# A change to a kernel

A Trainium2 kernel in raw Bass for eight cores. Each change is traced through the code before it is run; then its result is given, and at the end why.

## The inputs

From the reference program:

~~~python
kernel_name = 'mk_seq_postln_d1_jaxref_2048_4ccf0b'
~~~

The reference program's inputs, by name, type and shape, before any split over the cores:

~~~text
L0_attn_hidden_states: float32 [1, 8192, 2048]
L0_attn_wq: float32 [2048, 2048]
L0_attn_bq: float32 [2048]
L0_attn_wk: float32 [2048, 2048]
L0_attn_bk: float32 [2048]
L0_attn_wv: float32 [2048, 2048]
L0_attn_bv: float32 [2048]
L0_attn_wo: float32 [2048, 2048]
L0_attn_bo: float32 [2048]
L0_ffn_w_up: float32 [4096, 2048]
L0_ffn_w_down: float32 [2048, 4096]
~~~

## The kernel

This version passes the check below. Parts that the changes do not touch are left out, as marked.

~~~python
import math
import contextlib
import numpy as np
import concourse.bass as bass
import concourse.mybir as mybir
from concourse.ap import AP
from concourse.bass_utils import run_bass_kernel_spmd
F32 = mybir.dt.float32
BF16 = mybir.dt.bfloat16
F16 = mybir.dt.float16
F8 = mybir.dt.float8e4
AX = mybir.AluOpType
ACT = mybir.ActivationFunctionType
AXL = mybir.AxisListType
S, D, DF = 8192, 2048, 4096
NH, NCORES = 16, 8
T, NT = 1024, 8
# ... lines 18 to 20 left out
NCH, NFCH = 16, 32
# ... lines 22 to 25 left out
EPS = 1e-5
# ... lines 27 to 41 left out
ITEMS = _items()
SPLITS = [i for i in ITEMS if i[0] in "ktxv"] + _outs() + [("m", 0), ("z", 7)]
class Sig:
    def __init__(self, sem, name, marks):
        self.sem, self.name, self.n = sem, name, 0
        self.marks, self.seen = marks, {}
    def up(self, inst, key=None, by=1):
        inst.then_inc(self.sem, by)
        self.n += by
        if key is not None:
            self.seen[key] = self.n
        return inst
    def dma(self, inst, key=None):
        return self.up(inst, key, 16)
# ... lines 56 to 62 left out
def _order(c):
    own = np.arange(c * T, c * T + T)
# ... lines 65 to 67 left out
def _stage(inputs):
    def arr(name):
        return np.asarray(inputs["L0_" + name], np.float32)
    x = np.ascontiguousarray(arr("attn_hidden_states").reshape(S, D))
    h128, h4 = _hadamard(128), _hadamard(4)
    hh4 = np.zeros((128, 4 * 512), dtype=np.float32)
# ... lines 74 to 77 left out
    shared = {
        "wq": np.ascontiguousarray(arr("attn_wq")),
        "wk_t": np.ascontiguousarray(arr("attn_wk").T),
        "wv": np.ascontiguousarray(arr("attn_wv")),
        "wo": np.ascontiguousarray(arr("attn_wo")),
# ... lines 83 to 90 stand in the diff
        "bo": arr("attn_bo").reshape(1, D),
        "hh4": hh4,
        "ident": np.eye(128, dtype=np.float32),
    }
    xpad = np.concatenate([x, np.zeros((KW * NWIN, D), np.float32)])
    maps, orders = [], []
    for c in range(NCORES):
        t0 = c * T
        q0 = -(-t0 // 10) * 10
        nq = -(-(t0 + T) // 10) - q0 // 10
        xw = np.ascontiguousarray(xpad[q0:q0 + KW * NWIN])
        mask = np.zeros((128, 2, KW + 1), np.float32)
# ... lines 103 to 130 left out
def apx(view, off_elems, dims):
    return AP(view.tensor, view.offset + off_elems,
              [list(view.ap[0])] + [list(d) for d in dims])
def rows(view, n, off_elems, dims):
    return AP(view.tensor, view.offset + off_elems,
              [[view.ap[0][0], n]] + [list(d) for d in dims])
def build_program(marks):
# ... lines 138 to 140 left out
    def scratch(name, shape, dt):
        return nc.dram_tensor(name, shape, dt, kind="Internal").ap()
    x_far = din("x_far", [NXC, 128, XC])
    x_own = din("x_own", [T, D])
# ... lines 145 to 151 left out
    wup_d = din("wup", [NFCH, 128, D])
    wdn_d = din("wdn", [NFCH, 128, D])
    bq_d = din("bq_t", [128, NH])
    bk_d = din("bk_t", [128, NH])
    bv_d = din("bv_t", [128, NH])
    bo_d = din("bo", [1, D])
    mask_d = din("mask", [128, 2 * (KW + 1)])
    hh4_d = din("hh4", [128, 4 * 512])
# ... lines 160 to 168 stand in the diff
        def sig(name):
            s = Sig(ent(nc.semaphore(name)), name, marks)
            sigs.append(s)
            return s
        mem = ent(nc.sbuf_tensor("mem", [128, 53184], F32))
        pb = [ent(nc.psum_tensor(f"pb{i}", [128, 512], F32)) for i in range(8)]
        def at(off, cols, dt=F32):
            n = cols * {F32: 4, BF16: 2, F16: 2, F8: 1}[dt] // 4
            v = mem.ap()[:, off // 4: off // 4 + n]
            return v if dt == F32 else v.bitcast(dt)
# ... lines 179 to 197 left out
        xq = at(73728, NCH * T, BF16)
# ... lines 199 to 213 left out
        def stat(n):
            v = stats[:, st_n[0]:st_n[0] + n]
            st_n[0] += n
            return v
        wabs = stat(64)
        smax, ssum, sem_, sdinv, sa = (stat(NWIN) for _ in range(5))
        csv = stat(NH)
        xp, xo_s = stat(NXC), stat(NWIN * NCH)
        xtot, xown = stat(NCH), stat(NCH)
        wtot, wscale, winv, wtmp = (stat(2) for _ in range(4))
# ... lines 224 to 255 stand in the diff
        d_bp, d_m = sig("d_bp"), sig("d_m")
# ... lines 257 to 271 stand in the diff
        v_z, a_z, p_z = sig("v_z"), sig("a_z"), sig("p_z")
        v_f, a_f, p_f = sig("v_f"), sig("a_f"), sig("p_f")
        v_y, a_y, p_y = sig("v_y"), sig("a_y"), sig("p_y")
# ... lines 275 to 291 left out
        def blocks_at(n):
            out = []
            for lag, odd in ((5, 0), (8, 1)):
                m = n - lag
                if m >= 0 and m % 4 == 0 and m // 4 < 32:
                    out.append((2 * (m // 32) + odd, m // 4 % 8))
# ... lines 298 to 310 stand in the diff
                hb[use] = 3 + len(hb) % 3
        def sync_prog(sp):
            d_q.dma(sp.dma_start(out=xqt[:, :], in_=xo_d[NT - 1]), "all")
            d_c.dma(sp.dma_start(out=ident[:, :], in_=ident_d), "id")
            d_c.dma(sp.dma_start(out=bqt[:, :], in_=bq_d))
            d_c.dma(sp.dma_start(out=bkt[:, :], in_=bk_d))
            d_c.dma(sp.dma_start(out=bvt[:, :], in_=bv_d))
            d_c.dma(sp.dma_start(out=mask[:, :], in_=mask_d), "all")
            weights = {"q": wq_d, "k": wk_d, "v": wv_d, "o": wo_d}
            for i, (kind, n) in enumerate(ITEMS):
                if i >= 3:
                    last = ITEMS[i - 3]
                    if last[0] == "q":
                        sp.wait_ge(p_at.sem, p_at[last])
                    else:
                        sp.wait_ge(v_s.sem, v_s[last])
# ... lines 327 to 342 left out
                if kind == "o" and n >= 2 and n % 2 == 0:
# ... lines 344 to 346 left out
                    d_f[t % 2].dma(sp.dma_start(out=xts[t % 2][:, :],
                                                in_=xo_d[t]), ("f", t))
            sp.wait_ge(v_at.sem, v_at["band"])
            d_bp.dma(sp.dma_start(out=band_park, in_=band[:, :]), "all")
            for n in range(NFCH, NUP):
                fc = n % NFCH
                sp.wait_ge(p_f.sem, p_f["up", n - 4])
                if n < NFCH + 4:
                    for j in range(n - 4, NFCH):
# ... lines 356 to 422 stand in the diff
                if j >= NXS:
# ... lines 424 to 438 stand in the diff
                if r is None and s >= 32:
                    gp.wait_ge(p_z.sem, p_z[("z", 7), 3])
# ... lines 441 to 452 stand in the diff
            def claim(b):
                if b in seen_by:
                    s, key = seen_by[b]
                    te.wait_ge(s.sem, s[key])
            te.wait_ge(d_q.sem, d_q["all"])
            for cc in range(NCH):
                te.wait_ge(d_w[cc % 3].sem, d_w[cc % 3]["q", cc])
                for ns in range(4):
                    mm = te.matmul(
                        pb[ns][0:NQ, :], xqt[:, cc * 128:cc * 128 + NQ],
                        wsl[cc % 3][:, ns * 512:(ns + 1) * 512],
                        start=(cc == 0), stop=(cc == NCH - 1))
                p.up(mm, ("q", cc))
            te.wait_ge(d_c.sem, d_c["all"])
            te.wait_ge(v_at.sem, v_at["q"])
            for h in range(NH):
                mm = te.transpose(
# ... lines 470 to 473 left out
            for h in range(NH):
                if h % 4 == 0:
                    te.wait_ge(v_at.sem, v_at["qt", h // 4])
                mm = te.matmul(
# ... lines 478 to 493 left out
            for h in range(NH):
                te.wait_ge(v_s.sem, v_s["k", h])
                wh = halves(("k", h))
                for k in range(4):
                    b = (4 + h * 4 + k) % 8
                    claim(b)
                    for j in range(4):
                        c0 = (4 * k + j) * 128
                        mm = three(
# ... lines 503 to 528 left out
            def probs(bi):
                w0, nb = SBATCH[bi]
                te.wait_ge(v_at.sem, v_at["E", bi])
                for w in range(w0, w0 + nb):
# ... lines 533 to 535 left out
                    mm = te.transpose(
# ... lines 537 to 541 left out
            def mix(w):
# ... lines 543 to 545 left out
                for k in range(4):
                    b = mb(w, k)
                    claim(b)
                    for j in range(4):
                        c0 = (4 * k + j) * 128
                        mm = three(
# ... lines 552 to 580 left out
            for cc in range(NCH):
                te.wait_ge(v_s.sem, v_s["v", cc])
                wh = halves(("v", cc))
                for h in range(NH):
                    mm = three(
# ... lines 586 to 596 left out
            def out_proj(h):
# ... lines 598 to 600 left out
                for ns in range(4):
                    mm = three(
# ... lines 603 to 608 left out
            def had(it):
                te.wait_ge(v_s.sem, v_s[it])
                if it == ("f", 0):
                    te.wait_ge(d_hh.sem, d_hh["all"])
                for g in range(4):
                    claim(g)
                    for j in range(4):
                        for src in halves(it):
                            c0 = (4 * g + j) * 128
                            mm = te.matmul(
# ... lines 619 to 625 left out
            def flip_band():
                te.wait_ge(v_at.sem, v_at["band"])
                for k in range(4):
                    for j in range(4):
                        cc = 4 * k + j
                        mm = te.transpose(
# ... lines 632 to 635 left out
            def flipq(t):
                te.wait_ge(v_z.sem, v_z["q", t])
                for k in range(2):
# ... lines 639 to 641 left out
                    for j in range(8):
                        cc = 8 * k + j
                        mm = te.transpose(
# ... lines 645 to 669 left out
            te.wait_ge(a_z.sem, a_z["xq", NT - 1, 1])
            for b in range(8):
                claim(b)
            def up_proj(n):
                q = n // NFCH
                b = n % 3
                claim(b)
                if n < NFCH:
                    te.wait_ge(a_w.sem, a_w["sgn", 0, n])
                else:
                    te.wait_ge(d_up[n % 4].sem, d_up[n % 4][n])
# ... lines 681 to 690 stand in the diff
                n0 = t // 2 * NFCH + 4 * g
                te.wait_ge(v_f.sem, v_f["lo", n0 + 3])
                for j in range(4):
                    for ts in range(2):
                        src = (h2h if ts == 0 else h2l)[(n0 + j) % 12]
                        mm = te.matmul(
# ... lines 697 to 699 left out
                p.up(mm, ("h", t, g))
                seen_by[b] = ((a_f, ("g", t, g)) if g < 4
                              else (v_f, ("s1", t, g)))
            def flip2(t, k, b):
                claim(b)
                if k == 0:
                    te.wait_ge(v_f.sem, v_f["q", t])
                out = pb[b].ap().bitcast(F16)
                for j in range(8):
                    fc = 8 * k + j
                    mm = te.transpose(out[:, j * 128:(j + 1) * 128],
                                      hq16[:, fc * 128:(fc + 1) * 128],
                                      ident16[:, :])
                p.up(mm, ("t", t, k))
                seen_by[b] = (a_f, ("hq", t) if k == 3 else ("hqk", t, k))
            def wsum_dn():
                claim(7)
                te.wait_ge(v_w.sem, v_w["sum", 1])
# ... lines 718 to 764 stand in the diff
            v_at.up(ve.memset(negr[:, :], -RND), "consts")
            v = v_at
            def low(dst, src, it):
                ve.wait_ge(a_s.sem, a_s[it])
                v_s.up(ve.scalar_tensor_tensor(
                    dst, src, 1.0, halves(it)[0][0:dst.shape[0],
                                                 0:dst.shape[1]],
                    AX.bypass, AX.subtract), it)
# ... lines 773 to 780 left out
            ve.wait_ge(d_c.sem, d_c["all"])
# ... lines 782 to 981 left out
            def wsum(m):
                ve.wait_ge(a_w.sem, a_w["abs", m, 31])
# ... lines 984 to 992 left out
            def wround(m, j):
                s = 32 + 64 * m + j
                ve.wait_ge(d_ws[slot(s)].sem, d_ws[slot(s)][s])
                v_w.up(ve.tensor_scalar(
                    wst[slot(s)][:, :], wst[slot(s)][:, :], winv[:, m:m + 1], RND,
                    AX.mult, AX.add), ("rnd", m, j))
# ... lines 999 to 1047 left out
            def var(t):
                c = slice(t, t + 1)
                ve.wait_ge(a_z.sem, a_z["st", t])
                v.up(ve.tensor_scalar(zvar[:, c], zsq[:, c], 1.0 / (D * D),
                                      EPS, AX.mult, AX.add), ("var", t))
            def newton(v, sd, var_, r, sg, key):
                ve.wait_ge(sg.sem, sg[key])
                ve.wait_ge(v.sem, v.n)
                v.up(ve.reciprocal(r, sd))
                ve.wait_ge(v.sem, v.n)
                v.up(ve.tensor_tensor(r, var_, r, AX.mult))
                ve.wait_ge(v.sem, v.n)
                v.up(ve.tensor_tensor(r, r, sd, AX.add))
                ve.wait_ge(v.sem, v.n)
                v.up(ve.tensor_scalar(sd, r, 0.5, None, AX.mult))
                ve.wait_ge(v.sem, v.n)
                v.up(ve.reciprocal(r, sd))
            def quant(t):
# ... lines 1066 to 1075 left out
                if t >= 2:
                    ve.wait_ge(p_z.sem, p_z["xq", t - 2, 1])
# ... lines 1078 to 1096 left out
            ve.wait_ge(d_bo.sem, d_bo["all"])
# ... lines 1098 to 1105 left out
            ve.wait_ge(d_bp.sem, d_bp["all"])
# ... lines 1107 to 1124 left out
            v.up(ve.tensor_scalar(hk[:, :], hk[:, :], wscale[:, 0:1], C1,
                                  AX.mult, AX.mult))
            ve.wait_ge(v.sem, v.n)
            v.up(ve.scalar_tensor_tensor(hk[:, :], hk[:, :], C2, hk[:, :],
                                         AX.mult, AX.mult))
            ve.wait_ge(v.sem, v.n)
            v.up(ve.reciprocal(hlow[:, :], hk[:, :]))
            v.up(ve.tensor_tensor(hksd[:, :], hk[:, :], zsd[:, :], AX.mult))
            ve.wait_ge(v.sem, v.n)
            v.up(ve.tensor_scalar(hlow[:, :], hlow[:, :], EPS, None, AX.mult))
# ... lines 1135 to 1145 stand in the diff
                v.up(ve.scalar_tensor_tensor(
                    h2l[n % 12][:, :], pf[n % 2][:, :], 1.0,
                    h2h[n % 12][:, :], AX.bypass, AX.subtract), ("lo", n))
            def first(t, g):
# ... lines 1150 to 1153 left out
                ve.wait_ge(a_f.sem, a_f["g", t, i])
                ve.wait_ge(p_f.sem, p_f["h", t, g])
                v.up(ve.tensor_tensor(gc, ga, pb[b][:, :], AX.subtract))
# ... lines 1157 to 1159 left out
            def piece(t, k):
# ... lines 1161 to 1184 left out
                elif k == 10:
# ... lines 1186 to 1189 left out
                    v.up(ve.tensor_scalar(tmp[:, 8:9], tmp[:, 8:9],
                                          hlow[:, c], 1.0 / 127.0, AX.max,
                                          AX.mult))
                    ve.wait_ge(v.sem, v.n)
                    v.up(ve.reciprocal(tmp[:, 13:14], tmp[:, 8:9]))
                    v.up(ve.tensor_tensor(o2s[:, c], tmp[:, 8:9],
                                          hksd[:, c], AX.mult))
                else:
                    ve.wait_ge(v.sem, v.n)
                    if t >= 1:
                        ve.wait_ge(p_f.sem, p_f["t", t - 1, 3])
                    o = (k - 11) * 2048
                    v.up(ve.tensor_scalar(
# ... lines 1203 to 1209 stand in the diff
                if 1 <= n <= NUP:
                    split(n - 1)
                for t, g in (blocks_at(n - 1) if n >= 1 else []):
                    if g >= 4:
                        first(t, g)
                if q >= 1 and 3 <= s < 16:
                    piece(2 * (q - 1), s - 3)
                if q >= 1 and 17 <= s < 30:
# ... lines 1218 to 1271 stand in the diff
                for j in range(lo, min(hi, NXC)):
                    se.wait_ge(d_x[j % NXS].sem, d_x[j % NXS][j])
                    a_x.up(se.activation(
                        xsl[j % NXS][:, :], xsl[j % NXS][:, :], ACT.Identity,
                        accum_out=xp[:, j:j + 1]), j)
# ... lines 1277 to 1357 left out
            def wabsum(m, j):
                s = 64 * m + j
                se.wait_ge(d_ws[slot(s)].sem, d_ws[slot(s)][s])
                a_w.up(se.activation(
                    wst[slot(s)][:, :], wst[slot(s)][:, :], ACT.Abs,
                    accum_out=wabs[:, 32 * m + j:32 * m + j + 1]),
# ... lines 1364 to 1374 left out
            def wsign(m, j):
                s = 32 + 64 * m + j
                se.wait_ge(v_w.sem, v_w["rnd", m, j])
                if m == 0:
                    out = ups[j % 4]
                    if j >= 4:
# ... lines 1381 to 1389 stand in the diff
            se.wait_ge(v_at.sem, v_at["consts"])
            for h in range(NH):
                se.wait_ge(v_at.sem, v_at["cx", h] if h < NH - 1
                           else v_at["cx"])
                c = slice(h * 128, (h + 1) * 128)
                a.up(se.activation(chi[:, c], ctxt[:, c], ACT.Identity,
# ... lines 1396 to 1415 left out
            def query_high():
                se.wait_ge(v_z.sem, v_z["z7", 3])
                a_s.up(se.activation(halves(("z", 7))[0][:, :],
                                     slot_of(("f", 7))[:, :], ACT.Copy),
                       ("z", 7))
            def moments(t):
                se.wait_ge(v_z.sem, v_z["fz", t])
                a.up(se.activation(dump[:, :], fx[t][:, :], ACT.Square,
                                   accum_out=zsq[:, t:t + 1]), ("st", t))
            def root(t):
                se.wait_ge(v_z.sem, v_z["var", t])
                a.up(se.activation(zsd[:, t:t + 1], zvar[:, t:t + 1],
                                   ACT.Sqrt), ("sd", t))
            def ints(t):
# ... lines 1430 to 1436 stand in the diff
            high(("o", 0))
            high(("o", 1))
            for j in range(7):
                if j >= 1:
# ... lines 1441 to 1463 left out
            for t in range(3, NT):
# ... lines 1465 to 1468 left out
            sums(NFCH)
            ints(NT - 1)
            se.wait_ge(p_z.sem, p_z[("z", 7), 3])
# ... lines 1472 to 1490 stand in the diff
                se.wait_ge(p_f.sem, p_f["h", t, g])
# ... lines 1492 to 1548 stand in the diff
        block.tensor(tensor_prog)
        block.vector(vector_prog)
        block.scalar(scalar_prog)
    return nc, {(s.name, k): n for s in sigs for k, n in s.seen.items()}
def kernel(**inputs):
    maps, orders = _stage(inputs)
    _, counts = build_program({})
    nc, _ = build_program(counts)
    res = run_bass_kernel_spmd(nc, maps, core_ids=list(range(NCORES)))
    out = np.empty((S, D), np.float32)
# ... lines 1559 to 1561 left out
~~~

## The check

Each version is built for the chip and then run in the instruction-level simulator with its race detector on. The run must end, and the outputs must be finite and agree with the reference within bounds. A version can fail by a data race, a semaphore race, a deadlock, NaN or inf, wrong values, a read of memory that it has not written, or a refusal by the build. The simulator fills memory that was never written with NaN and refuses most reads of bytes that still belong to an earlier tile.

## Change 1, to the kernel above

~~~diff
--- before.py
+++ after.py
@@ -83,8 +83,9 @@
         "wup": np.ascontiguousarray(
             arr("ffn_w_up").reshape(NFCH, 128, NCH, 128)
             .transpose(0, 3, 2, 1).reshape(NFCH, 128, D)),
-        "wdn": np.ascontiguousarray(arr("ffn_w_down").T)
-        .reshape(NFCH, 128, D),
+        "wdn": np.ascontiguousarray(
+            arr("ffn_w_down").T.reshape(8, 4, 128, 4, 512)
+            .transpose(3, 0, 2, 1, 4).reshape(NFCH, 128, D)),
         "bq_t": np.ascontiguousarray(arr("attn_bq").reshape(NH, 128).T),
         "bk_t": np.ascontiguousarray(arr("attn_bk").reshape(NH, 128).T),
         "bv_t": np.ascontiguousarray(arr("attn_bv").reshape(NH, 128).T),
@@ -160,9 +161,7 @@
     ident_d = din("ident", [128, 128])
     y_out = nc.dram_tensor("y_out", [T, D], F32, kind="ExternalOutput").ap()
     wup_park = scratch("wup_park", [NFCH, 128, D // 2], BF16)
-    wdn_park = scratch("wdn_park", [NFCH, 128, D // 2], BF16)
     band_park = scratch("band_park", [128, D], F32)
-    hq_park = scratch("hq_park", [NT, 128, DF], BF16)
     sigs = []
     with contextlib.ExitStack() as stk:
         ent = stk.enter_context
@@ -224,32 +223,30 @@
         zmx, zsq, zvar, zsd, zmax, zlow = (stat(NT) for _ in range(6))
         zr, hk, hlow, hksd = (stat(NT) for _ in range(4))
         tmp = stat(16)
-        ysum, ysq = stat(NT), stat(NT)
+        ysum, ysq, ysum2, ysq2 = (stat(NT) for _ in range(4))
         o2s = stat(NT)
         negr = stat(1)
         gb = [at(16384 * i, DF) for i in range(3)]
         wk1 = at(49152, DF)
         hq16 = at(65536, DF, F16)
         wk2 = at(106496, DF)
-        hqst = at(122880, DF, BF16)
-        w8 = [at(131072 + 2048 * i, D, F8) for i in range(2)]
-        w8b = [at(131072 + 2048 * i, D // 2, BF16) for i in range(2)]
         ups = [at(135168 + 2048 * i, D, F8) for i in range(4)]
         upsb = [at(135168 + 2048 * i, D // 2, BF16) for i in range(4)]
-        rf = [at(143360 + 1024 * i, 256) for i in range(2)]
         pf = [at(145408 + 1024 * i, 256) for i in range(2)]
-        wst = [at(o, D) for o in (155648, 163840, 147456, 184448)]
+        wst = [at(o, D) for o in (155648, 163840, 147456)]
         h2h = [at(172032 + 512 * i, 256, BF16) for i in range(12)]
         h2l = [at(178176 + 512 * i, 256, BF16) for i in range(12)]
-        dn_off = [147456 + 2048 * i for i in range(12)] + \
-            [131072 + 2048 * i for i in range(6)] + \
-            [73728 + 2048 * i for i in range(14)]
-        dns = [at(o, D, F8) for o in dn_off]
-        dnsb = [at(o, D // 2, BF16) for o in dn_off]
-        hql = [at(32768 + 8192 * i, DF, BF16) for i in range(2)]
-        zls = [at(172032 + 8192 * i, D) for i in range(2)]
-        mrow = at(188416, D)
-        dump2 = [at(106496 + 4096 * i, D, BF16) for i in range(2)]
+        hq = [at(o, DF, BF16) for o in (73728, 81920, 122880, 90112, 32768,
+                                        98304, 40960, 49152)]
+        dn_off = [[131072, 133120, 143360, 184448, 186496, 188544, 190592,
+                   192640],
+                  [194688, 196736, 180224, 182272, 145408, 65536, 67584,
+                   69632]]
+        dns = [[at(o, D, F8) for o in d] for d in dn_off]
+        ys = [at(o, D) for o in (172032, 0, 8192, 16384, 24576, 57344,
+                                 106496, 114688)]
+        mrow = at(135168, D)
+        dump2 = at(135168, 1536, BF16)
         d_c, d_q, d_bo = sig("d_c"), sig("d_q"), sig("d_bo")
         d_w = [sig(f"d_w{i}") for i in range(3)]
         d_f = [sig(f"d_f{i}") for i in range(2)]
@@ -257,15 +254,10 @@
         d_hh = sig("d_hh")
         d_x = [sig(f"d_x{i}") for i in range(NXS)]
         d_ws = [sig(f"d_ws{i}") for i in range(4)]
-        d_wp = [sig(f"d_wp{i}") for i in range(2)]
         d_pk = [sig(f"d_pk{i}") for i in range(4)]
         d_up = [sig(f"d_up{i}") for i in range(4)]
-        d_hs = sig("d_hs")
-        d_dn = sig("d_dn")
-        d_dn2, d_dn3 = sig("d_dn2"), sig("d_dn3")
-        d_hl = [sig(f"d_hl{i}") for i in range(2)]
-        d_zl = [sig(f"d_zl{i}") for i in range(2)]
-        d_y = [sig(f"d_y{i}") for i in range(2)]
+        d_xo = [sig(f"d_xo{i}") for i in range(NT)]
+        d_y = sig("d_y")
         v_at, a_at, p_at = sig("v_at"), sig("a_at"), sig("p_at")
         a_x, a_s, v_s = sig("a_x"), sig("a_s"), sig("v_s")
         v_w, a_w, p_w = sig("v_w"), sig("a_w"), sig("p_w")
@@ -298,13 +290,21 @@
             return out
         NUP = 4 * NFCH
         def slot(s):
-            return s % 2 if s < 32 else s % 4
+            return s % 2 if s < 32 else s % 3
         def before(s):
             return max((r for r in range(s) if slot(r) == slot(s)),
                        default=None)
-        sum_at = {32 + j * 3 // 2: j for j in range(NFCH)}
-        rnd_at = {88 + j * 5 // 4: j for j in range(NFCH)}
+        sum_at = {32 + 2 * j: j for j in range(NFCH)}
+        rnd_at = {100 + j * 5 // 2: j for j in range(10)}
         sgn_at = {n + 2: j for n, j in rnd_at.items()}
+        def flips_at(n):
+            q, s = n // 32, n % 32
+            out = []
+            if 1 <= q <= 4 and 22 <= s < 26:
+                out.append((2 * (q - 1), s - 22))
+            if 2 <= q <= 5 and s < 4:
+                out.append((2 * (q - 2) + 1, s))
+            return out
         hb = {}
         for n in range(NUP + 9):
             for use in blocks_at(n):
@@ -356,67 +356,30 @@
                         sp.wait_ge(d_pk[j % 4].sem, d_pk[j % 4][j])
                 d_up[n % 4].dma(sp.dma_start(out=upsb[n % 4][:, :],
                                              in_=wup_park[fc]), n)
-                if n >= 32 and n % 32 == 25:
-                    tl = 2 * (n // 32 - 1)
-                    sp.wait_ge(a_f.sem, a_f["hq", tl])
-                    d_hs.dma(sp.dma_start(out=hq_park[tl], in_=hqst[:, :]),
-                             tl)
-                if n >= 64 and n % 32 == 6:
-                    tl = 2 * (n // 32 - 2) + 1
-                    sp.wait_ge(a_f.sem, a_f["hq", tl])
-                    d_hs.dma(sp.dma_start(out=hq_park[tl], in_=hqst[:, :]),
-                             tl)
-            for fc in range(14):
-                if fc < 2:
-                    sp.wait_ge(d_wp[fc].sem, d_wp[fc][30 + fc])
-                d_dn.dma(sp.dma_start(out=dnsb[fc][:, :], in_=wdn_park[fc]),
-                         "lo")
-            sp.wait_ge(d_hs.sem, d_hs[4])
-            sp.wait_ge(v_f.sem, v_f["s2", 5])
-            for t in range(2):
-                d_hl[t].dma(sp.dma_start(out=hql[t][:, :], in_=hq_park[t]), t)
+            def own(t):
+                d_xo[t].dma(sp.dma_start(
+                    out=ys[t][:, :], in_=x_own[t * 128:(t + 1) * 128, :]), t)
             sp.wait_ge(p_f.sem, p_f["up", NUP - 1])
-            for fc in range(14, 32):
-                (d_dn2 if fc < 24 else d_dn3).dma(sp.dma_start(
-                    out=dnsb[fc][:, :], in_=wdn_park[fc]),
-                    "a" if fc < 24 else "all")
-            sp.wait_ge(a_f.sem, a_f["hq", 5])
-            d_hs.dma(sp.dma_start(out=hq_park[5], in_=hqst[:, :]), 5)
-            sp.wait_ge(p_f.sem, p_f["h", 7, 7])
-            for t in range(2):
-                d_zl[t].dma(sp.dma_start(out=zls[t][:, :],
-                                         in_=x_own[t * 128:t * 128 + 128, :]),
-                            t)
             sp.wait_ge(d_bp.sem, d_bp["all"])
             d_m.dma(sp.dma_start(out=mrow[:, :],
                                  in_=bcast_rows(band_park[127:128, :], 128)),
                     "mean")
+            sp.wait_ge(p_f.sem, p_f["h", 7, 7])
+            own(0)
+            sp.wait_ge(v_f.sem, v_f["s2", 7])
+            for t in range(1, 5):
+                own(t)
+            sp.wait_ge(v_f.sem, v_f["q", 7])
+            for t in range(5, NT):
+                own(t)
+            sp.wait_ge(v_y.sem, v_y["m", 6])
+            d_m.dma(sp.dma_start(out=mrow[:, :], in_=band_park), "rows")
             for t in range(NT):
-                if t + 2 < NT:
-                    sp.wait_ge(p_y.sem, p_y["dn", t])
-                    if t + 2 == 6:
-                        sp.wait_ge(d_hs.sem, d_hs[7])
-                    d_hl[t % 2].dma(sp.dma_start(out=hql[t % 2][:, :],
-                                                 in_=hq_park[t + 2]), t + 2)
-                if t < 2:
-                    sp.wait_ge(a_f.sem, a_f["hq", 6 + t])
-                    d_hs.dma(sp.dma_start(out=hq_park[6 + t],
-                                          in_=hqst[:, :]), 6 + t)
                 sp.wait_ge(v_y.sem, v_y["y", t])
-                d_y[t % 2].dma(sp.dma_start(
-                    out=y_out[t * 128:(t + 1) * 128, :],
-                    in_=zls[t % 2][:, :]), t)
-                if t + 2 < NT:
-                    sp.wait_ge(d_y[t % 2].sem, d_y[t % 2][t])
-                    d_zl[t % 2].dma(sp.dma_start(
-                        out=zls[t % 2][:, :],
-                        in_=x_own[(t + 2) * 128:(t + 3) * 128, :]), t + 2)
-                if t == NT - 2:
-                    sp.wait_ge(v_y.sem, v_y["x", t])
-                    d_m.dma(sp.dma_start(out=mrow[:, :], in_=band_park),
-                            "rows")
-            sp.wait_ge(d_y[0].sem, d_y[0][NT - 2])
-            sp.wait_ge(d_y[1].sem, d_y[1][NT - 1])
+                d_y.dma(sp.dma_start(
+                    out=y_out[t * 128:(t + 1) * 128, :], in_=ys[t][:, :]),
+                    "all")
+            sp.wait_ge(d_y.sem, d_y["all"])
         def gpsimd_prog(gp):
             d_hh.dma(gp.dma_start(out=hh4[:, :], in_=hh4_d), "all")
             for j in range(NXC):
@@ -424,15 +387,6 @@
                     gp.wait_ge(a_x.sem, a_x[j - NXS])
                 d_x[j % NXS].dma(gp.dma_start(out=xsl[j % NXS][:, :],
                                               in_=x_far[j]), j)
-            def park(r):
-                m, j = r // 64, r % 32
-                gp.wait_ge(a_w.sem, a_w["sgn", m, j])
-                if m == 0:
-                    d_pk[j % 4].dma(gp.dma_start(out=wup_park[j],
-                                                 in_=upsb[j % 4][:, :]), j)
-                else:
-                    d_wp[j % 2].dma(gp.dma_start(out=wdn_park[j],
-                                                 in_=w8b[j % 2][:, :]), j)
             gp.wait_ge(a_x.sem, a_x[NXC - 1])
             for s in range(128):
                 r = before(s)
@@ -441,12 +395,14 @@
                 elif r is not None and r // 32 % 2 == 0:
                     gp.wait_ge(a_w.sem, a_w["abs", r // 64, r % 32])
                 elif r is not None:
-                    park(r)
+                    j = r % 32
+                    gp.wait_ge(a_w.sem, a_w["sgn", r // 64, j])
+                    if r < 64:
+                        d_pk[j % 4].dma(gp.dma_start(
+                            out=wup_park[j], in_=upsb[j % 4][:, :]), j)
                 d_ws[slot(s)].dma(gp.dma_start(
                     out=wst[slot(s)][:, :],
                     in_=(wup_d if s < 64 else wdn_d)[s % 32]), s)
-            for r in range(124, 128):
-                park(r)
         def tensor_prog(te):
             p = p_at
             seen_by = {}
@@ -681,10 +637,10 @@
                 for cc in range(NCH):
                     mm = te.matmul(
                         pb[b][:, 0:256], ups[n % 4][:, cc * 128:(cc + 1) * 128],
-                        xq[:, cc * T + q * 256:cc * T + (q + 1) * 256],
+                        xq[:, q * 4096 + cc * 256:q * 4096 + cc * 256 + 256],
                         start=(cc == 0), stop=(cc == NCH - 1))
                 p.up(mm, ("up", n))
-                seen_by[b] = (a_f, ("r", n))
+                seen_by[b] = (v_f, ("sq", n))
             def had2(t, g):
                 b = hb[t, g]
                 claim(b)
@@ -718,47 +674,40 @@
                 p_w.up(te.matmul(pb[7][:, 0:1], ones[:, :], wtot[:, 1:2],
                                  start=True, stop=True), 1)
                 seen_by[7] = (v_w, ("tot", 1))
-            for n in range(NUP + 5):
+            def flips(n):
+                for t, k in flips_at(n):
+                    flip2(t, k, 6 + k % 2)
+            for n in range(NUP + 9):
                 if n < NUP:
                     up_proj(n)
                 for t, g in blocks_at(n):
                     had2(t, g)
-                q, s = n // 32, n % 32
-                if q >= 1 and 17 <= s < 21 and n < NUP:
-                    flip2(2 * (q - 1), s - 17, 6 + s % 2)
-                if q >= 1 and s >= 30 and n < NUP:
-                    flip2(2 * (q - 1) + 1, s - 30, 6 + s % 2)
-                if q >= 2 and s < 2 and n < NUP + 2:
-                    flip2(2 * (q - 2) + 1, s + 2, 6 + s % 2)
-                if n == 86:
+                flips(n)
+                if n == 98:
                     wsum_dn()
-            p = p_y
-            for t in range(NT):
-                b0 = t % 2 * 4
-                for ns in range(4):
-                    claim(b0 + ns)
-                te.wait_ge(d_hl[t % 2].sem, d_hl[t % 2][t])
+            def down(t, q):
+                b = (q * NT + t) % 6
+                claim(b)
+                te.wait_ge(a_f.sem, a_f["hq", t])
                 for fc in range(NFCH):
-                    if t == 0 and fc == 0:
-                        te.wait_ge(d_dn.sem, d_dn["lo"])
-                    if t == 0 and fc == 14:
-                        te.wait_ge(d_dn2.sem, d_dn2["a"])
-                    if t == 0 and fc == 24:
-                        te.wait_ge(d_dn3.sem, d_dn3["all"])
-                    for ns in range(4):
-                        mm = te.matmul(
-                            pb[b0 + ns][:, :],
-                            hql[t % 2][:, fc * 128:(fc + 1) * 128],
-                            dns[fc][:, ns * 512:(ns + 1) * 512],
-                            start=(fc == 0), stop=(fc == NFCH - 1))
-                p.up(mm, ("dn", t))
-                for ns in range(4):
-                    seen_by[b0 + ns] = (v_y, ("z", t))
-                if t < 2:
-                    p = p_f
-                    for k in range(4):
-                        flip2(6 + t, k, 4 * (1 - t) + k)
-                    p = p_y
+                    if t == 0 and fc % 4 == 0:
+                        te.wait_ge(a_w.sem, a_w["sgn", 1, 8 * q + fc // 4])
+                    mm = te.matmul(
+                        pb[b][:, :], hq[t][:, fc * 128:(fc + 1) * 128],
+                        dns[q % 2][fc // 4][:, fc % 4 * 512:
+                                            fc % 4 * 512 + 512],
+                        start=(fc == 0), stop=(fc == NFCH - 1))
+                p_y.up(mm, ("dn", t, q))
+                seen_by[b] = (v_y, ("z", t, q))
+            for q in range(4):
+                for t in range(NT):
+                    if q == 0 and t == 4:
+                        for n in range(150, 154):
+                            flips(n)
+                    if q == 0 and t == 6:
+                        for n in range(160, 164):
+                            flips(n)
+                    down(t, q)
         def vector_prog(ve):
             v_at.up(ve.memset(ones[:, :], 1.0))
             v_at.up(ve.memset(sm[:, :], 0.0))
@@ -1135,11 +1084,12 @@
             ve.wait_ge(v.sem, v.n)
             v = v_f
             def square(n):
-                ve.wait_ge(a_f.sem, a_f["r", n])
+                ve.wait_ge(p_f.sem, p_f["up", n])
                 if n >= 2:
                     ve.wait_ge(v.sem, v.seen["lo", n - 2])
-                v.up(ve.tensor_tensor(pf[n % 2][:, :], rf[n % 2][:, :],
-                                      rf[n % 2][:, :], AX.mult), ("sq", n))
+                v.up(ve.scalar_tensor_tensor(
+                    pf[n % 2][:, :], pb[n % 3][:, 0:256], 0.0,
+                    pb[n % 3][:, 0:256], AX.max, AX.mult), ("sq", n))
             def split(n):
                 ve.wait_ge(a_f.sem, a_f["hi", n])
                 ve.wait_ge(v.sem, v.seen["sq", n])
@@ -1203,7 +1153,7 @@
                         hq16[:, o:o + 2048], wk2[:, o:o + 2048],
                         tmp[:, 13:14], RND16, AX.mult, AX.add),
                         ("q", t) if k == 12 else None)
-            for n in range(NUP + 32):
+            for n in range(NUP + 30):
                 q, s = n // 32, n % 32
                 if n < NUP:
                     square(n)
@@ -1218,54 +1168,75 @@
                     piece(2 * (q - 1) + 1, s - 17)
                 if n + 3 < NFCH:
                     wround(0, n + 3)
-                if n == 81:
+                if n == 96:
                     wsum(1)
-                if n == 87:
+                if n == 99:
                     wscl(1, pb[7])
                 if n in rnd_at:
                     wround(1, rnd_at[n])
+                if n == 144:
+                    wround(1, 10)
+                    wround(1, 11)
             v = v_y
-            for t in range(NT):
+            ve.wait_ge(v_f.sem, v_f.n)
+            v.up(ve.tensor_scalar(o2s[:, :], o2s[:, :], wscale[:, 1:2], None,
+                                  AX.mult))
+            ve.wait_ge(v.sem, v.n)
+            def block(t, q):
+                c = slice(q * 512, (q + 1) * 512)
+                if q == 0:
+                    ve.wait_ge(d_xo[t].sem, d_xo[t][t])
+                ve.wait_ge(p_y.sem, p_y["dn", t, q])
+                v.up(ve.scalar_tensor_tensor(
+                    ys[t][:, c], pb[(q * NT + t) % 6][:, :], o2s[:, t:t + 1],
+                    ys[t][:, c], AX.mult, AX.add), ("z", t, q))
+            def add_rows(t):
+                ve.wait_ge(d_m.sem, d_m["mean" if t < NT - 1 else "rows"])
+                ve.wait_ge(v.sem, v.n)
+                v.up(ve.tensor_tensor(ys[t][:, :], ys[t][:, :], mrow[:, :],
+                                      AX.add), ("m", t))
+                ve.wait_ge(v.sem, v.n)
+            def output(t):
                 c = slice(t, t + 1)
-                z = zls[t % 2]
-                b0 = t % 2 * 4
-                if t == 0:
-                    ve.wait_ge(v_f.sem, v_f.n)
-                    v.up(ve.tensor_scalar(o2s[:, :], o2s[:, :],
-                                          wscale[:, 1:2], None, AX.mult))
-                    ve.wait_ge(v.sem, v.n)
-                ve.wait_ge(d_zl[t % 2].sem, d_zl[t % 2][t])
-                ve.wait_ge(d_m.sem, d_m["mean" if t < NT - 1 else "rows"])
-                v.up(ve.tensor_tensor(z[:, :], z[:, :], mrow[:, :], AX.add),
-                     ("x", t))
-                ve.wait_ge(v.sem, v.n)
-                ve.wait_ge(p_y.sem, p_y["dn", t])
-                for ns in range(4):
-                    cc = slice(ns * 512, (ns + 1) * 512)
-                    v.up(ve.scalar_tensor_tensor(
-                        z[:, cc], pb[b0 + ns][:, :], o2s[:, c], z[:, cc],
-                        AX.mult, AX.add), ("z", t))
                 ve.wait_ge(a_y.sem, a_y["st", t])
-                v.up(ve.tensor_scalar(tmp[:, 0:1], ysum[:, c], 1.0 / D, None,
-                                      AX.mult))
-                v.up(ve.tensor_scalar(tmp[:, 1:2], ysq[:, c], 1.0 / D, None,
-                                      AX.mult))
+                v.up(ve.tensor_tensor(tmp[:, 0:1], ysum[:, c], ysum2[:, c],
+                                      AX.add))
+                v.up(ve.tensor_tensor(tmp[:, 1:2], ysq[:, c], ysq2[:, c],
+                                      AX.add))
                 v.up(ve.tensor_scalar(tmp[:, 2:3], zvar[:, c], EPS, None,
                                       AX.mult))
                 ve.wait_ge(v.sem, v.n)
+                v.up(ve.tensor_scalar(tmp[:, 0:1], tmp[:, 0:1], 1.0 / D, None,
+                                      AX.mult))
+                v.up(ve.scalar_tensor_tensor(
+                    tmp[:, 1:2], tmp[:, 1:2], 1.0 / D, tmp[:, 2:3], AX.mult,
+                    AX.add))
+                ve.wait_ge(v.sem, v.n)
                 v.up(ve.tensor_tensor(tmp[:, 3:4], tmp[:, 0:1], tmp[:, 0:1],
                                       AX.mult))
-                v.up(ve.tensor_tensor(tmp[:, 1:2], tmp[:, 1:2], tmp[:, 2:3],
-                                      AX.add))
                 ve.wait_ge(v.sem, v.n)
                 v.up(ve.tensor_tensor(tmp[:, 1:2], tmp[:, 1:2], tmp[:, 3:4],
                                       AX.subtract), ("var", t))
                 newton(v, tmp[:, 4:5], tmp[:, 1:2], tmp[:, 5:6], a_y,
                        ("sd", t))
                 ve.wait_ge(v.sem, v.n)
-                v.up(ve.tensor_scalar(z[:, :], z[:, :], tmp[:, 0:1],
+                v.up(ve.tensor_scalar(ys[t][:, :], ys[t][:, :], tmp[:, 0:1],
                                       tmp[:, 5:6], AX.subtract, AX.mult),
                      ("y", t))
+            for q in range(4):
+                for t in range(NT):
+                    if q == 2 and t == 0:
+                        add_rows(NT - 1)
+                    block(t, q)
+                    if q == 0 and t < 4:
+                        wround(1, 12 + t)
+                    if q in (1, 2):
+                        wround(1, 8 * q + 8 + t)
+                    if q == 1 and t < NT - 1:
+                        add_rows(t)
+                    if q == 3 and t >= 1:
+                        output(t - 1)
+            output(NT - 1)
         def scalar_prog(se):
             a = a_at
             def far(lo, hi):
@@ -1381,9 +1352,13 @@
                         se.wait_ge(p_f.sem, p_f["up", j - 4])
                         se.wait_ge(d_pk[j % 4].sem, d_pk[j % 4][j - 4])
                 else:
-                    out = w8[j % 2]
-                    if j >= 2:
-                        se.wait_ge(d_wp[j % 2].sem, d_wp[j % 2][j - 2])
+                    out = dns[j // 8 % 2][j % 8]
+                    if 10 <= j < 13:
+                        se.wait_ge(p_f.sem, p_f["h", 7, 7])
+                    elif 13 <= j < 16:
+                        se.wait_ge(p_f.sem, p_f["t", 7, 3])
+                    elif j >= 16:
+                        se.wait_ge(p_y.sem, p_y["dn", NT - 1, j // 8 - 2])
                 a_w.up(se.activation(out[:, :], wst[slot(s)][:, :],
                                      ACT.Sign, bias=negr[:, :],
                                      saturate=False), ("sgn", m, j))
@@ -1430,7 +1405,8 @@
                 for k in range(2):
                     se.wait_ge(p_z.sem, p_z["xq", t, k])
                     a.up(se.activation(
-                        apx(xq, 8 * k * T + t * 128, [[T, 8], [1, 128]]),
+                        apx(xq, t // 2 * 4096 + 8 * k * 256 + t % 2 * 128,
+                            [[256, 8], [1, 128]]),
                         apx(pb[4 + t % 2 * 2 + k].ap().bitcast(F16), 0,
                             [[128, 8], [1, 128]]),
                         ACT.Copy, bias=-RND16), ("xq", t, k))
@@ -1472,19 +1448,13 @@
             wsign(0, 0)
             wsign(0, 1)
             a = a_f
-            def relu(n):
-                se.wait_ge(p_f.sem, p_f["up", n])
-                if n >= 2:
-                    se.wait_ge(v_f.sem, v_f["sq", n - 2])
-                    se.wait_ge(a.sem, a.seen["hi", n - 2])
-                a.up(se.activation(rf[n % 2][:, :], pb[n % 3][:, 0:256],
-                                   ACT.Relu), ("r", n))
-                se.wait_ge(a.sem, a.n)
+            def big(n):
+                se.wait_ge(v_f.sem, v_f["sq", n])
                 if n >= 12:
                     t = (n - 12) // NFCH * 2
                     se.wait_ge(p_f.sem, p_f["h", t + 1, (n - 12) % 32 // 4])
-                a.up(se.activation(h2h[n % 12][:, :], rf[n % 2][:, :],
-                                   ACT.Square), ("hi", n))
+                a.up(se.activation(h2h[n % 12][:, :], pf[n % 2][:, :],
+                                   ACT.Copy), ("hi", n))
             def keep(t, g):
                 if t >= 3 and g == 0:
                     se.wait_ge(v_f.sem, v_f["s2", t - 3])
@@ -1492,57 +1462,64 @@
                 a.up(se.activation(gb[t % 3][:, g * 512:(g + 1) * 512],
                                    pb[hb[t, g]][:, :], ACT.Copy),
                      ("g", t, g))
-            def ints2(t, k, b):
+            def ints2(t, k):
                 se.wait_ge(p_f.sem, p_f["t", t, k])
-                if t >= 1 and k == 0:
-                    se.wait_ge(d_hs.sem, d_hs[t - 1])
-                a.up(se.activation(hqst[:, k * 1024:(k + 1) * 1024],
-                                   pb[b].ap().bitcast(F16), ACT.Copy,
+                if t in (4, 6) and k == 0:
+                    se.wait_ge(v_f.sem, v_f["s2", 5])
+                a.up(se.activation(hq[t][:, k * 1024:(k + 1) * 1024],
+                                   pb[6 + k % 2].ap().bitcast(F16), ACT.Copy,
                                    bias=-RND16),
                      ("hqk", t, k) if k < 3 else ("hq", t))
-            for n in range(NUP + 5):
-                q, s = n // 32, n % 32
+            for n in range(NUP + 9):
                 if n < NUP:
-                    relu(n)
+                    big(n)
                 for t, g in blocks_at(n):
                     if g < 4:
                         keep(t, g)
-                if q >= 1 and 17 <= s < 21 and n < NUP:
-                    ints2(2 * (q - 1), s - 17, 6 + s % 2)
-                if q >= 1 and s >= 30 and n < NUP:
-                    ints2(2 * (q - 1) + 1, s - 30, 6 + s % 2)
-                if q >= 2 and s < 2 and n < NUP + 2:
-                    ints2(2 * (q - 2) + 1, s + 2, 6 + s % 2)
+                for t, k in flips_at(n):
+                    ints2(t, k)
                 if n + 2 < NFCH:
                     wsign(0, n + 2)
                 if n in sum_at:
                     wabsum(1, sum_at[n])
                 if n in sgn_at:
                     wsign(1, sgn_at[n])
+            for k in range(4):
+                ints2(6, k)
+            wsign(1, 10)
+            wsign(1, 11)
+            for k in range(4):
+                ints2(7, k)
+            wsign(1, 12)
+            wsign(1, 13)
+            wsign(1, 14)
+            wsign(1, 15)
             a = a_y
-            def last(t):
-                z = zls[t % 2]
-                se.wait_ge(v_y.sem, v_y["z", t])
-                if t == 0:
-                    se.wait_ge(v_f.sem, v_f["q", 7])
-                a.up(se.activation(dump2[0][:, :], z[:, :], ACT.Identity,
-                                   accum_out=ysum[:, t:t + 1]))
-                a.up(se.activation(dump2[1][:, :], z[:, :], ACT.Square,
-                                   accum_out=ysq[:, t:t + 1]), ("st", t))
+            def moments2(t, lo, hi, total, squares):
+                z = ys[t][:, lo:hi]
+                a.up(se.activation(dump2[:, 0:hi - lo], z, ACT.Identity,
+                                   accum_out=total[:, t:t + 1]))
+                a.up(se.activation(dump2[:, 0:hi - lo], z, ACT.Square,
+                                   accum_out=squares[:, t:t + 1]),
+                     ("st", t) if hi == D else None)
+            def root2(t):
                 se.wait_ge(v_y.sem, v_y["var", t])
                 a.up(se.activation(tmp[:, 4:5], tmp[:, 1:2], ACT.Sqrt),
                      ("sd", t))
-            a = a_f
-            for k in range(4):
-                ints2(6, k, 4 + k)
-            a = a_y
-            last(0)
-            a = a_f
-            for k in range(4):
-                ints2(7, k, k)
-            a = a_y
-            for t in range(1, NT):
-                last(t)
+            for q in range(1, 4):
+                for t in range(NT):
+                    if q < 3:
+                        wsign(1, 8 * q + 8 + t)
+                    if q >= 2:
+                        se.wait_ge(v_y.sem, v_y["z", t, q])
+                    if q == 2:
+                        se.wait_ge(v_y.sem, v_y["m", NT - 1])
+                        moments2(t, 0, 1536, ysum, ysq)
+                    if q == 3:
+                        moments2(t, 1536, D, ysum2, ysq2)
+                        if t >= 1:
+                            root2(t - 1)
+            root2(NT - 1)
         block = ent(nc.Block())
         block.sync(sync_prog)
         block.gpsimd(gpsimd_prog)
~~~

### Trace

1. Hunks in order.
   - `_stage`: `wdn` is permuted into quarters.
   - Scratch: `wdn_park` and `hq_park` go.
   - Buffers: `rf`, `hqst`, `w8`, `zls` and `hql` go. Eight `hq`, eight `ys` and two sets of eight `dns` come. `mrow` and `dump2` move to 135168, `wst` has three slots, and two `stat(NT)` are added.
   - Semaphores: `d_wp, d_hs, d_dn*, d_hl, d_zl` go. `d_xo` and a single `d_y` come.
   - Tables: `slot`, `sum_at`, `rnd_at`, `flips_at`.
   - Sync: the loads of `ys` and `mrow`, and the stores.
   - GpSimd: parking moves inline.
   - Tensor: new `xq` indices, new claim key `("sq", n)`, `flips`, `down(t, q)` on banks 0..5.
   - Vector: `square` reads PSUM directly; `block`, `add_rows` and `output` are new.
   - Scalar: `big` replaces `relu`; new `wsign` targets, `ints2`, `moments2`.

2. Weight order. The reshape gives (g 8, f 4, p 128, q 4, col 512), and the transpose gives (q, g, p, f, col). Row j = 8q+g holds column f*512+col. `down` reads `dns[q % 2][fc // 4]` at `fc % 4 * 512`, so fc=13 takes g=3, f=1. `wsign` writes `dns[j // 8 % 2][j % 8]`. These agree.

3. `xq` layout. The write starts at `t // 2 * 4096 + 8 * k * 256 + t % 2 * 128` with step 256. For t=3, k=1, cc=8 this is 4096+2048+128. The read for q=1, cc=8 covers 4096+2048..+256, whose second half is token tile 3. Correct.

4. Do the `hq` tiles overwrite live `xq`? Quarter q spans 73728+8192q.
   - `hq[0]` is written at n=54, after quarter 0's last matmul at n=31.
   - `hq[1]` is written at n=64 (quarter 1 ends at 63), `hq[3]` at n=96 (quarter 2 ends at 95), and `hq[5]` at n=128 (quarter 3 ends at 127).
   - The wait on `p_f["t", t, k]` covers the earlier matmuls, since the Trainium skill's TensorE page states that matmuls complete in program order. Closed.

5. Can `hq[4]` deadlock on `s2, 5`? The Scalar engine waits at n=118 after `big(118)`, so Vector can reach the pieces of n=119, which is `piece(5, 6)`. The lines that set `s2` are left out. The retained `keep(3, 0)` at n=40 waits for `s2, 0`, and `piece(0, k)` runs at n=35+k. Vector can reach only n=41 there, so `s2` falls at k<=6 in a version that completes. Tile 5 then reaches it by n=119. Closed.

6. Weight slots. s=32 is slot 2 with no predecessor, and waits for `p_z[("z", 7), 3]`. s=33 and 34 follow 30 and 31. Later s follows s-3, so s=35..66 parks j=0..31. Sync at n=32 waits for `d_pk` of 28..31, which the cumulative counts make cover all parks. Where `wround(0, 0..2)` stands is left out, so a stall there cannot be ruled on. Down weights: round j at 100+5j/2 needs sign j-3, issued about 5.5 trips earlier. Closed.

7. `dns` space.
   - j=10, 11 (180224..184320, in `h2l`) and j=12 (`pf`) wait for `p_f["h", 7, 7]`, and that product follows `lo` 127.
   - j=13..15 lie in `hq16` and wait for `p_f["t", 7, 3]`.
   - j=16..31 wait for the previous user's `dn` 7.
   - j=8, 9 reach 198784. The owner of bytes from 196608 up is in left-out lines, as is the width of `stats`.

8. `ys` and `mrow`. `ys[0]` waits for `h 7 7`, `ys[1..4]` for `s2 7`, and `ys[5..7]` for `q 7`. `mrow` covers `ups` after `up` 127. The rows load waits for `m 6`, and `dump2` overlays `mrow` only after `se.wait_ge(v_y.sem, v_y["m", NT - 1])`. Closed.

9. Tail order. Scalar holds sign 12 until tile 7's flips. PE reaches those after `down(5, 0)`, which uses bank 5 and needs no `z`. Vector's `wround(1, 15)` waits for load 111, hence for sign 12. PE does not need Vector there beyond `q 7`, produced at n=157, the last trip of `range(NUP + 30)`. `down(6, 0)` claims bank 0 by `z 0 0`, already issued before `wround(1, 15)`. No cycle.

10. Banks. `down` uses (8q+t)%6 and `block` reads the same expression. `seen_by` carries `("z", t, q)`. Banks 6 and 7 belong to the flips. `wsum_dn` at n=98 claims bank 7 after `hqk 3 1`, and flip (3,3) at n=99 claims `tot 1`. No conflict.

11. Operands of the new square. The line is `scalar_tensor_tensor(pf[n % 2][:, :], pb[n % 3][:, 0:256], 0.0, pb[n % 3][:, 0:256], AX.max, AX.mult)`. `pb` is made by `nc.psum_tensor`, so both tensor inputs are PSUM. The removed form read `rf` twice, from SBUF, after a Scalar `Relu` had evacuated the bank. The Trainium skill's PSUM page allows a VectorE instruction at most one tensor input from PSUM, and says the second of two reads as zeros with no error from the chip. The pointer-scalar exception does not apply: in1 is a [128, 256] tensor. Two views of the same bank are still two tensor inputs. Every n from 0 to 127 issues this instruction.

12. Other new Vector operands. `block` reads one PSUM tile, one [P,1] scalar and one SBUF tensor. `output` takes only SBUF. `big` reads `pf` on Scalar, ordered by `sq n`; the next write of `pf[n % 2]` follows `lo n`, which follows `hi n`. These are legal.

13. Consequence. If the operand rule is enforced when the instruction is built, the kernel is refused. If it is not and the simulator follows the chip, `max(x, 0) * 0` makes every hidden value zero. The row scale is floored by `hlow`, so the outputs stay finite but lose the whole feed-forward term. Only a simulator that reads both inputs would give the intended squares. The quoted rule is about the chip and does not settle which of these comes first.

14. Weighing. The slots, the overlays and the tail order all close on printed lines. The double PSUM read is in every trip and breaks an operand rule on any schedule. A build check on operands would be met before any value is computed, so refusal is the leading forecast, with wrong values next. The unseen owner of 196608..198784 and the unseen `stats` width remain small extra risks.

Verdict before the run: the build refuses it (chance of passing: 22 in 100).

### Result

The version was refused by the build.

~~~text
AssertionError: scalar_tensor_tensor: in0 and in1 cannot both be in PSUM; an instruction reads at most one non-scalar input from PSUM (copy one to SBUF first)
  line 1532, in kernel: _, counts = build_program({})
  line 1527, in build_program: block.vector(vector_prog)
  line 1159, in vector_prog: square(n)
  line 1090, in square: v.up(ve.scalar_tensor_tensor(
~~~

## Trying a fix

Step 11 found this fault: the refused `scalar_tensor_tensor` at line 1090 is the one in `square`, whose `in0` and `in1` are both `pb[n % 3][:, 0:256]`. The clamp must first leave PSUM for SBUF, and `pf[n % 2]` is already free there.

~~~diff
--- before.py
+++ after.py
@@ -1088,7 +1088,9 @@
                 if n >= 2:
                     ve.wait_ge(v.sem, v.seen["lo", n - 2])
-                v.up(ve.scalar_tensor_tensor(
-                    pf[n % 2][:, :], pb[n % 3][:, 0:256], 0.0,
-                    pb[n % 3][:, 0:256], AX.max, AX.mult), ("sq", n))
+                v.up(ve.tensor_scalar(pf[n % 2][:, :], pb[n % 3][:, 0:256],
+                                      0.0, None, AX.max))
+                ve.wait_ge(v.sem, v.n)
+                v.up(ve.tensor_tensor(pf[n % 2][:, :], pf[n % 2][:, :],
+                                      pf[n % 2][:, :], AX.mult), ("sq", n))
             def split(n):
                 ve.wait_ge(a_f.sem, a_f["hi", n])
~~~

Each Vector instruction now has at most one PSUM tensor input. The wait on `v.n` orders the in-place square after the clamp, and `("sq", n)` still releases the bank and `pf`. No buffer is added; `v_f` gains 128 counts. The refusal came before any schedule ran, so a hidden fault remains possible: the owners of the bytes from 196608 up and the width of `stats` are not printed. That keeps the odds moderate. Chance of passing: 70 in 100.

The patched version failed with a data race.

~~~text
RaceCondition: Single-core race (core 0)
WRITE(mem) without proper synchronization with prior op WRITE(mem) which is Activation instruction #674, but this WRITE is only synchronized with Activation instructions through #672.
Prior Instruction I-13549 : ACT Activation out=[dt.bfloat16@mem_set+67584:[[106368, 128], [1, 1536]], dt.float32@mem_set+53113:[[53184, 128], [1, 1]]] in=[dt.float32@mem_set+43008:[[53184, 128], [1, 1536]], 0, 1, 0] func=ActivationFunctionType.Identity  update:S[a_y]++1
Current Instruction I-13550 : ACT Activation out=[dt.bfloat16@mem_set+67584:[[106368, 128], [1, 1536]], dt.float32@mem_set+53121:[[53184, 128], [1, 1]]] in=[dt.float32@mem_set+43008:[[53184, 128], [1, 1536]], 0, 1, 0] func=ActivationFunctionType.Square  update:S[a_y]++1
~~~

### A second try, on top of the first

The first fault is gone: the build passed and the run reached the tail, where another fault it hid now shows. I-13549 (Identity, #674) and I-13550 (Square) read 1536 columns from float 43008, byte 172032: `ys[0]` in `moments2(0, 0, 1536, ysum, ysq)`. Both write bfloat16 element 67584, byte 135168: `dump2`. The second is synchronized only through #672. The change merged two `dump2` buffers into one and dropped the per-tile round trip through `var`, so two buffers alone would collide at the next tile. Each activation must wait on `a_y` before the next writes. Same slip in `output`: `tmp[:, 0:1]` is rewritten with no wait on the previous `y`, which reads it; formerly the wait after the `mrow` add stood between. A wait on `v.n` mends that.

~~~diff
--- before.py
+++ after.py
@@ -1200,4 +1200,5 @@
                 ve.wait_ge(v.sem, v.n)
             def output(t):
+                ve.wait_ge(v.sem, v.n)
                 c = slice(t, t + 1)
                 ve.wait_ge(a_y.sem, a_y["st", t])
@@ -1502,7 +1503,9 @@
                 a.up(se.activation(dump2[:, 0:hi - lo], z, ACT.Identity,
                                    accum_out=total[:, t:t + 1]))
+                se.wait_ge(a.sem, a.n)
                 a.up(se.activation(dump2[:, 0:hi - lo], z, ACT.Square,
                                    accum_out=squares[:, t:t + 1]),
                      ("st", t) if hi == D else None)
+                se.wait_ge(a.sem, a.n)
             def root2(t):
                 se.wait_ge(v_y.sem, v_y["var", t])
~~~

Every write of `dump2` now follows the completion of the one before it, within a tile and across tiles and quarters. Each wait counts only increments of its own engine's earlier instructions, so no cycle can arise. No memory is added. The detector had reached the first moments of the third quarter; what remains unrun is the later blocks, the output steps and the final values, so a small risk of another race or of wrong values stays. Chance of passing: 81 in 100.

The patched version passed the check.

The pass confirms that the operand fault and the `dump2` race are cured; the patched version was not run on a chip. The first patch adds a Vector instruction and a wait to each call of `square`; the second orders each `Identity` before its `Square`, and each pair before the next. The wait added in `output` was not run alone, so the slip named there is not proven, nor is the claim that "two buffers alone would collide".

## Why change 1 failed

A VectorE instruction may take at most one tensor input from PSUM, by the builder's own assertion and the Trainium skill's PSUM page. Before the change, `relu` moved the bank into SBUF `rf` on ScalarE, so `square` had no PSUM input at all.

The second rule is the race detector's: two ScalarE writes to the same bytes need an ordering the detector can follow, even though one engine issues both in program order. Before the change, each tile's two activations wrote `dump2[0]` and `dump2[1]`, and the wait on `v_y["var", t]` stood before the next tile's pair. No printed line reads `dump2`; it only receives the stream beside `accum_out`. By the printed lines the order of these writes therefore changes no output value, and the waits on `a_y` serve to give the detector its ordering.

On a chip. The build refuses this version, so no program exists and nothing reaches a chip.

The trace in hindsight. Step 11 decided it by naming both PSUM inputs. Step 13 left open whether the builder enforces the rule; the message settles that it does. Step 8 closed `dump2` against `mrow` and missed its back-to-back writes on ScalarE, so step 14's statement that the overlays all close was too strong. The same statement counts the slots as closed on printed lines, although step 6 could not place `wround(0, 0..2)`. Steps 6 and 7 left open the place of `wround(0, 0..2)`, the bytes up to 198784 and the width of `stats`; the patched version keeps all three as they were and passes.

To carry over. When a change drops an evacuation copy and lets a VectorE instruction read PSUM directly, count its non-scalar PSUM inputs: squaring by passing the same bank as in0 and in1 counts as two. When it merges two dump buffers into one, look for an ordering between their writes, even on one engine.
